# A change to a kernel

A Trainium2 kernel in raw Bass. Each change is traced through the code before it is run; then its result is given, and at the end why.

## The inputs

From the reference program:

~~~python
kernel_name = 'mk_decoder_postln_d1_seqx_r8_4dee4f'
~~~

The reference program's inputs, by name, type and shape:

~~~text
x: float32 [16, 56, 128]
ctx_768: float32 [16, 1500, 96]
L0_attn_in_proj_w: float32 [128, 288]
L0_attn_conv_w: float32 [4, 1, 288]
L0_attn_conv_b: float32 [288]
L0_attn_theta: float32 [1, 1, 32, 4, 4]
L0_attn_decay_slopes: float32 [28]
L0_attn_anchor_slopes: float32 [4]
L0_attn_score_scale: float32 [32]
L0_attn_deriv_logits: float32 [3]
L0_attn_norm_scale: float32 [32]
L0_attn_W_re: float32 [16, 4]
L0_attn_W_im: float32 [16, 4]
L0_attn_out_proj_w: float32 [128, 128]
L0_xattn_Wq: float32 [128, 128]
L0_xattn_bq: float32 [128]
L0_xattn_Wk: float32 [96, 128]
L0_xattn_bk: float32 [128]
L0_xattn_Wv: float32 [96, 128]
L0_xattn_bv: float32 [128]
L0_ffn_Wr: float32 [8, 128]
L0_ffn_br: float32 [8]
L0_ffn_W1: float32 [8, 512, 128]
L0_ffn_b1: float32 [8, 512]
L0_ffn_W2: float32 [8, 128, 512]
L0_ffn_b2: float32 [8, 128]
L0_ffn_gamma: float32 [128]
L0_ffn_beta: float32 [128]
~~~

## The kernel

This version passes the check below. Parts that the changes do not touch are left out, as marked.

~~~python
from contextlib import ExitStack
from math import log, pi, sqrt
import numpy as np
import concourse.bass as bass
from concourse import mybir
ALU = mybir.AluOpType
ACT = mybir.ActivationFunctionType
AX = mybir.AxisListType
F32 = mybir.dt.float32
F16 = mybir.dt.float16
U32 = mybir.dt.uint32
B, L, D = 16, 56, 128
K, H, M = 32, 4, 4
TAPS = 4
SK, DC = 1500, 96
E, F = 8, 512
T = B * L
HALVES = 2
HB = B // HALVES
HW = HB * L
PAIRS = B // 2
PT = 2 * L
PPH = PAIRS // HALVES
GAP = 64
GT = GAP + L
KP, KC = 125, 12
SN = 500
SB = SK // SN
FC = F // 128
HT = 128
WS = 16.0
# ... lines 32 to 40 stand in the diff
    at, n = {}, 0
    for name, width in names:
# ... lines 43 to 45 left out
class Own:
    def __init__(self, eng, sem):
        self.eng, self.sem, self.base, self.n = eng, sem, 0, 0
    def turn(self, base):
        self.base, self.n = base, 0
    def mark(self, ins):
        ins.then_inc(self.sem, 1)
        self.n += 1
        return self.base + self.n
    def need(self, value):
        self.eng.wait_ge(self.sem, value)
def decoder_kernel(nc, x_T, x_tok, ctx, ctx_T, first, conv_w, small, w_1, w_2, out):
    with ExitStack() as stack:
        def sb(name, shape, dt=F32):
            return stack.enter_context(nc.sbuf_tensor(name, shape, dt))
        def sem(name):
            return stack.enter_context(nc.semaphore(name))
        bank = stack.enter_context(nc.psum_tensor("bank", [128, 8, 512], F32))
        at1, n1 = places(FIRST)
# ... lines 65 to 76 stand in the diff
        time_w = sb("time_w", [128, L])
        reset = sb("reset", [128, M * HW])
        cst = sb("cst", [128, 4])
        sp = sb("sp", [128, 4])
# ... lines 81 to 108 stand in the diff
        qk_sb = sb("qk_sb", [DC + 1, PT])
        neg_max = sb("neg_max", [128, 1])
        u_sb = sb("u_sb", [GT, DC + 1])
        uT_sb = sb("uT_sb", [DC + 1, PT])
        rden = sb("rden", [PT, 1])
        res = sb("res", [PT, D])
        x2_now = sb("x2_now", [PT, D])
        stat = sb("stat", [PT, PAIRS, 6])
        mv = sb("mv", [PT, PAIRS, 2])
# ... lines 118 to 134 stand in the diff
        top = sb("top", [PT, PAIRS, 8])
        topi = sb("topi", [PT, PAIRS, 8], U32)
        topf = sb("topf", [PT, PAIRS, 2])
        tsm = sb("tsm", [PT, 6, PAIRS])
        rw = sb("rw", [PT, PAIRS, E])
        rws = sb("rws", [PT, PAIRS, E])
# ... lines 141 to 148 stand in the diff
        s_ctxT = [sem(f"ctxT_loaded_{s}") for s in range(2)]
        s_w = [sem(f"expert_weights_loaded_{s}") for s in range(4)]
        s_zero = sem("pads_set")
        s_cst = sem("constants_set")
# ... lines 153 to 159 stand in the diff
        s_sd = sem("small_dve")
        s_gate = sem("gate_read")
        s_phase = sem("phase_reduced")
        s_trig = sem("sines_done")
        s_turns = sem("whole_turns_done")
        s_poly = sem("weighted_polynomial_done")
        s_im = sem("sin_terms_done")
        s_sum = sem("sums_done")
        s_sq = sem("squares_done")
        s_blk = sem("group_weights_ready")
        s_y = sem("y_done")
# ... lines 171 to 179 left out
        s_x1T = sem("x1T_ready")
# ... lines 181 to 195 left out
        m_pad = sem("hidden_pads_set")
        mo_v = sem("vector_experts_own")
# ... lines 198 to 211 stand in the diff
                for j in range(2):
                    sp_.dma_start(ctxT_slot[0:DC, s, j, :], ctx_T[2 * i + j]).then_inc(s_ctxT[s], 16)
            def ctx_rows(i, s):
                for j in range(2):
                    sp_.dma_start(ctx_slot[:, s, j, :, 0:DC],
                                  ctx[2 * i + j]).then_inc(s_ctx[s], 16)
            def load_w(which, e, s):
                src = (w_1, w_2)[which][e]
                sp_.dma_start(w_raw[:, s, which, :], src).then_inc(s_w[2 * which + s], 16)
# ... lines 221 to 226 left out
            with sp_.Fori(0, PAIRS // 2 - 1) as t:
                for s in range(2):
                    sp_.wait_ge(a_s, 2 * t + s + 1)
                    ctx_pair(2 * t + s + 2, s)
                    sp_.wait_ge(a_pv, 2 * t + s + 1)
                    ctx_rows(2 * t + s + 2, s)
            with sp_.Fori(0, E // 2 - 1) as t:
                for s in range(2):
                    for which in range(2):
                        sp_.wait_ge(m_wl, 4 * t + 2 * s + 1 + which)
                        load_w(which, 2 * t + s + 2, s)
            for half in range(HALVES):
                w = slice(half * PPH, (half + 1) * PPH)
                sp_.wait_ge(f_out, half + 1)
                sp_.dma_start(out.rearrange("(i p) d -> p i d", p=PT)[:, w, :], x1[:, w, :]).then_inc(s_store, 16)
# ... lines 242 to 268 stand in the diff
                        j = n * M + m
# ... lines 270 to 287 stand in the diff
            def query_keys(i):
                pe.wait_ge(a_qsb, i + 1)
                pe.matmul(bank[0:DC + 1, 7, 128:128 + PT], par("w_k"), q_sb[:], start=True, stop=True).then_inc(a_qk, 1)
            def scores(i, s, turn):
                pe.wait_ge(a_qksb, i + 1)
                pe.wait_ge(s_ctxT[s], turn)
                for j, rows in ((0, GAP), (1, L)):
                    for n in range(SB):
                        mm = pe.matmul(bank[j * GAP:j * GAP + rows, n, 0:SN], qk_sb[:, j * L:j * L + rows],
                                       ctxT_slot[:, s, j, n * SN:(n + 1) * SN], start=True, stop=True)
                mm.then_inc(a_s, 1)
            def turn_weights(i):
                pe.wait_ge(a_exp, i + 1)
                for c in range(KC):
                    mm = pe.transpose(bank[0:KP, 3 + c // 4, (c % 4) * GT:(c % 4 + 1) * GT],
                                      exp_sb[:, c * KP:(c + 1) * KP], ident[0:GT, 0:GT])
                    if c % 4 == 3:
                        mm.then_inc(a_t, 1)
            def context_sum(i, s, turn, after_first):
# ... lines 307 to 310 left out
                for j, rows in ((0, GAP), (1, L)):
                    for c in range(KC):
                        mm = pe.matmul(bank[j * GAP:j * GAP + rows, 6, 0:DC + 1],
                                       expT_sb[:, c, j * GAP:j * GAP + rows], ctx_slot[:, s, j, c, :],
                                       start=(c == 0), stop=(c == KC - 1))
                mm.then_inc(a_pv, 1)
            def turn_sum(i):
                pe.wait_ge(a_u, i + 1)
                pe.transpose(bank[0:DC + 1, 7, 256:256 + GT], u_sb[:], ident[0:GT, 0:GT]).then_inc(a_ut, 1)
            def values(i):
                pe.wait_ge(a_utsb, i + 1)
                pe.matmul(bank[0:PT, 6, 128:128 + D + 1], uT_sb[:], w_v[:], start=True, stop=True).then_inc(a_r, 1)
            def turn_x2(i):
                pe.wait_ge(a_x2, i + 1)
                pe.transpose(bank[:, 7, 384:384 + PT], x2_now[:], ident[0:PT, 0:PT]).then_inc(a_x2t, 1)
            def attend_turn(i, s, ctx_now, ctxT_next, first=False, last=False):
# ... lines 327 to 333 left out
                if not first:
# ... lines 335 to 337 left out
                if not last:
                    if not first:
                        pe.wait_ge(a_utsb, i)
                    query_keys(i + 1)
                if not first:
                    values(i - 1)
                if not last:
# ... lines 345 to 355 stand in the diff
                attend_turn(2 * t + 2, 0, 32 * t + 32, 32 * t + 64)
            attend_turn(PAIRS - 1, 1, 16 * PAIRS, None, last=True)
# ... lines 358 to 362 left out
            def hidden(e, s, first=False):
                pe.wait_ge(m_wl, 2 * e + 1)
                for f in range(FC):
# ... lines 366 to 368 left out
                    for n, (w, x) in enumerate(((w1h, x2h), (w1h, x2l), (w1l, x2h))):
                        for c in range(HALVES):
                            mm = pe.matmul(bank[:, 2 * (f % 2) + c, 0:HW], w[:, s, fs],
                                           x[:, c * HW:(c + 1) * HW], start=(n == 0), stop=(n == 2))
                            if n == 2:
                                mm.then_inc(m_l1, 1)
            def outs(e, s):
                pe.wait_ge(m_wl, 2 * e + 2)
                pe.wait_ge(m_hl, 8 * e + 8)
                for half in range(HALVES):
                    pe.wait_ge(m_acc, 2 * e + 1 + half)
                    for j in range(PPH):
                        for f in range(FC):
                            for n, (h_, w_) in enumerate(((hh, w2h), (hh, w2l), (hl, w2h))):
                                mm = pe.matmul(bank[:, 4 + 2 * s + half, j * D:(j + 1) * D],
                                               h_[:, s, f, half * PPH + j, :], w_[:, s, f, :],
                                               start=(f == 0 and n == 0), stop=(f == FC - 1 and n == 2))
                    mm.then_inc(m_l2, 1)
            pe.wait_ge(a_x2T, PAIRS + 1)
            for i in range(PAIRS):
                mm = pe.matmul(bank[0:PT, 4, i * E:(i + 1) * E], x2T[:, i * PT:(i + 1) * PT], par("w_r"),
                               start=True, stop=True)
            mm.then_inc(m_log, 1)
# ... lines 392 to 394 left out
            for i in range(PAIRS):
                mm = pe.transpose(bank[0:E, 4 + i // PPH, (i % PPH) * PT:(i % PPH + 1) * PT], rw[:, i, :],
                                  ident[0:PT, 0:PT])
            mm.then_inc(m_rt, 1)
            pe.wait_ge(m_rwT, 1)
            for i in range(PAIRS):
                mm = pe.matmul(bank[0:PT, 6 + i // PPH, (i % PPH) * D:(i % PPH + 1) * D],
                               rwT[:, i * PT:(i + 1) * PT], par("b_2", E), start=True, stop=True)
            mm.then_inc(m_l2, 2)
# ... lines 404 to 412 left out
        def _(act):
            own = Own(act, own_a)
            act.preload_act_table_set("natural_log_exp_and_others")
            act.wait_ge(s_sd, 1)
            nc.scalar.activation(sp[:, 1:2], sp[:, 0:1], ACT.Exp, scale=-1.0).then_inc(s_sp, 1)
            nc.scalar.activation(dsm[:, 4:7], dsm[:, 0:3], ACT.Exp).then_inc(s_sp, 1)
            act.wait_ge(s_sp, 1)
            act.wait_ge(s_cst, 1)
            nc.scalar.activation(sp[:, 2:3], sp[:, 1:2], ACT.Ln, bias=cst[:, C_ONE:C_ONE + 1]).then_inc(s_sp, 1)
# ... lines 422 to 451 stand in the diff
                    if c:
                        act.wait_ge(s_ss, c)
                    w = slice(n * M * HW, (n + 1) * M * HW)
                    nc.scalar.activation(squares[:, w], sums[:, w], ACT.Square).then_inc(s_sq, 1)
            def factor(c):
                act.wait_ge(s_v, c + 1)
                a = own.mark(nc.scalar.activation(sc[:, c, :], sc[:, c, :], ACT.Ln, scale=2.0 ** -V_DOWN))
                own.need(a)
                nc.scalar.activation(sc[:, c, :], sc[:, c, :], ACT.Exp, scale=-0.5,
                                     bias=cst[:, C_FACTOR:C_FACTOR + 1]).then_inc(s_f, 1)
            def inv_std(own_, var, tmp, to, done):
# ... lines 463 to 483 stand in the diff
                nc.scalar.activation(q_sb[:], bank[:, 7, 0:PT], ACT.Identity, bias=qbias[:],
                                     scale=1.0 / sqrt(D)).then_inc(a_qsb, 1)
            def attend_turn(i, first=False, last=False):
                act.wait_ge(a_max, i + 1)
                nc.scalar.activation(exp_sb.rearrange("q (n k) -> q n k", n=SB), bank[0:GT, 0:SB, 0:SN], ACT.Exp,
                                     bias=neg_max[0:GT, :]).then_inc(a_exp, 1)
# ... lines 490 to 492 left out
                nc.scalar.copy(expT_sb[:, 0:4, :], bank[0:KP, 3, 0:4 * GT].rearrange("p (c q) -> p c q", c=4)
                               ).then_inc(a_et, 1)
                if not first:
                    after_sum(i - 1)
            def after_sum(i):
                act.wait_ge(a_ut, i + 1)
                nc.scalar.copy(uT_sb[:].rearrange("d (j l) -> d j l", j=2),
                               bank[0:DC + 1, 7, 256:256 + 2 * GAP].rearrange("d (j l) -> d j l", j=2)[:, :, 0:L]
                               ).then_inc(a_utsb, 1)
                act.wait_ge(a_res, i + 1)
# ... lines 503 to 508 stand in the diff
                attend_turn(2 * t + 1)
                attend_turn(2 * t + 2)
# ... lines 511 to 513 left out
            def relu(e, s, first=False):
                nc.scalar.copy(b1_now[:, s, :], b1_at(e)).then_inc(m_b1, 1)
                for f in range(FC):
                    for c in range(HALVES):
# ... lines 518 to 523 left out
                        nc.scalar.activation(hh[:, s, f, c * PPH:(c + 1) * PPH, 0:PT], bank[:, g % 4, 0:HW]
                                             .rearrange("p (j t) -> p j t", j=PPH), ACT.Relu, scale=1.0 / WS,
                                             bias=b1_now[:, s, f:f + 1])
                        if not (first and g < 4):
                            act.wait_ge(m_hl, 8 * e + g - 3)
                        nc.scalar.activation(hid[:, g % 4, :], bank[:, g % 4, 0:HW], ACT.Relu, scale=1.0 / WS,
                                             bias=b1_now[:, s, f:f + 1]).then_inc(m_relu, 1)
# ... lines 531 to 534 left out
            nc.scalar.activation(tsm[:, 1, :], tsm[:, 0, :], ACT.Exp).then_inc(m_e, 1)
            relu(0, 0, first=True)
            act.wait_ge(m_rt, 1)
            nc.scalar.copy(rwT[:].rearrange("e (h t) -> e h t", h=2), bank[0:E, 4:6, 0:HW]).then_inc(m_rwT, 1)
# ... lines 539 to 547 left out
        def _(dve):
# ... lines 549 to 551 left out
            ones = own.mark(V.memset(w_v[:, D:D + 1], 0.0))
            V.memset(cst[:, C_EPS:C_EPS + 1], LN_EPS)
            V.memset(cst[:, C_HALFPI:C_HALFPI + 1], pi / 2)
            V.memset(cst[:, C_FACTOR:C_FACTOR + 1], -0.5 * V_DOWN * log(2.0) - log(2.0))
            V.memset(cst[:, C_ONE:C_ONE + 1], 1.0).then_inc(s_cst, 1)
# ... lines 557 to 567 stand in the diff
            V.tensor_scalar(dsm[:, 0:3], par("deriv"), dsm[:, 3:4], None, ALU.subtract).then_inc(s_sd, 1)
            own.mark(V.tensor_scalar(theta_t[:], par("theta"), 1.0 / (2 * pi), None, ALU.mult))
            dve.wait_ge(s_sp, 3)
            a = own.mark(V.scalar_tensor_tensor(sp[:, 3:4], par("slope"), 0.0, sp[:, 2:3], ALU.max, ALU.add))
            own.need(a)
            V.tensor_scalar(sp[:, 3:4], sp[:, 3:4], -1.0, None, ALU.mult).then_inc(s_sd, 1)
            V.tensor_tensor(sbias[:], par("conv_b")[:, 2:3], par("score_scale"), ALU.mult).then_inc(s_sd, 1)
            V.tensor_scalar(qbias[:], par("b_q"), 1.0 / sqrt(D), None, ALU.mult).then_inc(s_sd, 1)
            a = own.mark(V.tensor_reduce(dsm[:, 7:8], dsm[:, 4:7], AX.X, ALU.add))
            own.need(a)
            a = own.mark(V.reciprocal(dsm[:, 7:8], dsm[:, 7:8]))
            own.need(a)
# ... lines 580 to 585 stand in the diff
            own.need(a)
            for j in range(2 * M):
                ins = V.tensor_tensor(w_blk[:, j, :].rearrange("p (k h) -> p k h", k=K),
                                      w_rin[:, j, :].unsqueeze(1).broadcast_to([128, K, H]),
# ... lines 590 to 631 stand in the diff
                a = own.mark(V.tensor_scalar(sc[:, c, :], sums[:, 2 * W:2 * W + HW], 1e-4, sqrt(LN_EPS),
                                             ALU.max, ALU.mult))
                own.need(a)
                return own.mark(V.tensor_tensor(sc[:, c, :], sc[:, c, :], sc[:, c, :], ALU.mult))
            def split(which, e, s, turn, own_):
                raw = w_raw[:, s, which, :]
                high, low = ((w1h[:, s, :], w1l[:, s, :]),
                             (w2h[:, s].rearrange("p f d -> p (f d)"), w2l[:, s].rearrange("p f d -> p (f d)")))[which]
                dve.wait_ge(s_w[2 * which + s], turn)
# ... lines 641 to 669 stand in the diff
                                             .rearrange("p (j d) -> p j d", j=PPH), xtok[:, w, :], ALU.add))
# ... lines 671 to 673 left out
                own.need(a)
# ... lines 675 to 686 stand in the diff
                dve.wait_ge(a_qk, i + 1)
                V.tensor_copy(qk_sb[:], bank[0:DC + 1, 7, 128:128 + PT]).then_inc(a_qksb, 1)
            def maximum(i):
                dve.wait_ge(a_s, i + 1)
                V.tensor_reduce(neg_max[0:GT, :], bank[0:GT, 0:SB, 0:SN], AX.XY, ALU.max,
                                negate=True).then_inc(a_max, 1)
            def x2T_copy(i):
                dve.wait_ge(a_x2t, i + 1)
                V.tensor_copy(x2T[:, bass.ds(i * PT, PT)], bank[:, 7, 384:384 + PT]).then_inc(a_x2T, 1)
            def sum_copy(i):
                dve.wait_ge(a_pv, i + 1)
                V.tensor_copy(u_sb[:], bank[0:GT, 6, 0:DC + 1]).then_inc(a_u, 1)
# ... lines 699 to 703 left out
            def attended(i, second):
# ... lines 705 to 718 left out
                V.tensor_scalar(x2_now[:], res[:], mv[:, 0, 0:1], rstd[:, 0:1], ALU.subtract,
                                ALU.mult).then_inc(a_x2, 1)
            def attend_turn(i, first=False, second=False, last=False):
                maximum(i)
                if not first and not second:
                    x2T_copy(i - 2)
                if not first:
                    sum_copy(i - 1)
                turned_copy(i)
                if not last:
                    query_keys(i + 1)
# ... lines 730 to 735 stand in the diff
                loop.turn(6 * t - 3)
# ... lines 737 to 745 left out
            def hidden_low(e, s):
                for f in range(FC):
                    for c in range(HALVES):
# ... lines 749 to 751 left out
                        V.tensor_tensor(hl[:, s, f, w, 0:PT], hid[:, g % 4, :].rearrange("p (j t) -> p j t", j=PPH),
                                        hh[:, s, f, w, 0:PT], ALU.subtract).then_inc(m_hl, 1)
            def add_outs(e, s):
                for half in range(HALVES):
                    dve.wait_ge(m_l2, 2 * e + half + 3)
                    dve.wait_ge(m_acc, 2 * e + half + 3)
                    for j in range(PPH):
                        i = half * PPH + j
                        wt = rws[:, i, bass.ds(e, 1)]
                        ins = V.scalar_tensor_tensor(acc[:, i, :], bank[0:PT, 4 + 2 * s + half, j * D:(j + 1) * D],
                                                     wt, acc[:, i, :], ALU.mult, ALU.add)
                    ins.then_inc(m_acc, 1)
# ... lines 764 to 773 left out
            V.tensor_tensor(tsm[:, 0, :], top[:, :, 1], top[:, :, 0], ALU.subtract).then_inc(m_e, 1)
# ... lines 775 to 793 left out
            V.tensor_scalar(rws[:], rw[:], 1.0 / WS, None, ALU.mult).then_inc(m_rw, 1)
# ... lines 795 to 800 left out
            ins.then_inc(m_acc, 4)
# ... lines 802 to 818 left out
            for n in range(2):
                for half in range(HALVES):
# ... lines 821 to 825 left out
                    for j in range(half * PPH, (half + 1) * PPH):
                        ins = V.bn_aggr(mv[:, j, :], stat[:, j, :])
                    ins.then_inc(f_var, 1)
                for half in range(HALVES):
# ... lines 830 to 832 left out
                    for j in range(half * PPH, (half + 1) * PPH):
                        ins = V.tensor_scalar(to[:, j, :], acc[:, j, :], mv[:, j, 0:1], rstd[:, j:j + 1],
                                              ALU.subtract, ALU.mult)
                    if n:
                        ins.then_inc(f_out, 1)
# ... lines 838 to 845 left out
                    a = own.mark(V.tensor_tensor(acc[:, w, :], acc[:, w, :], x2b[:, w, :], ALU.add))
                    own.need(a)
        @block.gpsimd
        def _(pool):
            own = Own(pool, own_g)
            G = nc.gpsimd
            G.memset(xpad[:, :, 0:TAPS - 1], 0.0).then_inc(s_zero, 1)
            for s in range(2):
                a = own.mark(G.memset(ctx_slot[:, s, :, :, DC:DC + 1], 1.0))
            own.need(a)
            G.memset(ctxT_slot[DC:DC + 1], 1.0).then_inc(s_ones, 1)
# ... lines 857 to 878 stand in the diff
                pool.wait_ge(a_x2, i + 1)
                G.tensor_copy(x2[:, bass.ds(i, 1), :].rearrange("p i d -> p (i d)"), x2_now[:]).then_inc(a_x2s, 1)
                pool.wait_ge(a_x2T, i + 2)
                xs = bass.ds(i * PT, PT)
                a = loop.mark(G.tensor_copy(x2h[:, xs], x2T[:, xs]))
                loop.need(a)
                G.tensor_tensor(x2l[:, xs], x2T[:, xs], x2h[:, xs], ALU.subtract).then_inc(a_x2s, 1)
            with pool.Fori(0, PAIRS) as i:
# ... lines 887 to 893 stand in the diff
    return nc
def kernel(x, ctx_768, L0_attn_in_proj_w, L0_attn_conv_w, L0_attn_conv_b, L0_attn_theta, L0_attn_decay_slopes,
# ... lines 896 to 901 left out
    def f32(a):
        return np.asarray(a)
    def rows(a):
        return np.broadcast_to(f32(a).reshape(1, -1), (128, f32(a).size))
    def pad(a):
        a = f32(a)
        return np.concatenate([a, np.zeros((128 - a.shape[0], a.shape[1]), a.dtype)])
    x = f32(x)
    w_in, cw, cb = f32(L0_attn_in_proj_w), f32(L0_attn_conv_w).reshape(TAPS, -1), f32(L0_attn_conv_b).reshape(1, -1)
    w_in, cw, cb = (np.concatenate([a[:, :2 * D], np.repeat(a[:, 2 * D:], H, axis=1)], axis=1) for a in (w_in, cw, cb))
    group = np.arange(128) // H
    pos = np.arange(L)
    dist = np.where((np.arange(128) < H * (K - 4))[:, None], (L - 1 - pos)[None], pos[None]).astype(np.float32)
# ... lines 915 to 920 stand in the diff
        "score_scale": np.repeat(f32(L0_attn_score_scale), H)[:, None],
        "deriv": rows(L0_attn_deriv_logits),
        "norm_scale": np.tile(ns, (K, 1)),
        "w_ri": np.tile(w_ri.reshape(H, 2 * M * H), (K, 1)),
        "group_mask": (group[:, None] == group[None]).astype(np.float32),
        "ident": np.eye(128, dtype=np.float32),
        "w_out": f32(L0_attn_out_proj_w),
        "w_q": f32(L0_xattn_Wq),
        "b_q": f32(L0_xattn_bq)[:, None],
        "w_k": np.concatenate([f32(L0_xattn_Wk), f32(L0_xattn_bk)[None]]).T,
# ... lines 931 to 934 left out
        "beta": rows(L0_ffn_beta),
        "b_1": f32(L0_ffn_b1).reshape(E * FC, 128).T,
        "b_2": pad(L0_ffn_b2),
        "iota": rows(np.arange(E, dtype=np.float32)),
    }
    ctx = f32(ctx_768)
    arrays = {
        "x_T": x.reshape(T, D).T,
# ... lines 943 to 950 stand in the diff
    }
    arrays = {name: np.ascontiguousarray(a) for name, a in arrays.items()}
# ... lines 953 to 955 left out
    out = nc.dram_tensor("out", (T, D), F32, kind="ExternalOutput").ap()
    decoder_kernel(nc, *args, out)
    ran = run_bass_kernel_spmd(nc, [arrays], core_ids=[0])
    return ran.results[0]["out"].reshape(B, L, D)
~~~

## The check

Each version is built for the chip and then run in the instruction-level simulator with its race detector on. The run must end, and the outputs must be finite and agree with the reference within bounds. A version can fail by a data race, a semaphore race, a deadlock, NaN or inf, wrong values, a read of memory that it has not written, or a refusal by the build. The simulator fills memory that was never written with NaN and refuses most reads of bytes that still belong to an earlier tile. The race detector takes semaphore waits and drains, with what follows from them, as order. Queue order serves between TensorE's matmuls and transposes, except in the row-tile case below; on another engine it does not order a compute instruction's write after an earlier compute instruction's read, whatever the distance. It also counts as data races, when nothing orders them, two engines on one PSUM bank and 32-partition quadrant, reads included; two matmuls from different row tiles of one tiling mode into one bank and quadrant; and two Pool instructions in which different Q7 cores both read or both write the same 16 partitions, the cores being counted from each operand's start partition. A wait on an engine's compute instruction covers its earlier compute instructions. Most reads of SBUF or PSUM bytes last written under another tensor's name are refused, padding included.

## Change 1, to the kernel above

~~~diff
--- before.py
+++ after.py
@@ -32,9 +32,8 @@
 MAGIC = 1.5 * 2.0 ** 23
 LN_EPS = 1e-5
 V_DOWN = 20
-FIRST = [("w_in", 3 * D), ("conv_b", 3)]
-SMALL = [("theta", M), ("slope", 1), ("dist", L), ("score_scale", 1), ("deriv", 3), ("norm_scale", 2 * M),
-         ("w_ri", 2 * M * H), ("group_mask", D), ("ident", D), ("w_out", D), ("w_q", D), ("b_q", 1),
+FIRST = [("w_in", 3 * D), ("conv_b", 3), ("theta", M), ("slope", 1), ("dist", L), ("score_scale", 1), ("deriv", 3)]
+SMALL = [("norm_scale", 2 * M), ("w_ri", 2 * M * H), ("group_mask", D), ("ident", D), ("w_out", D), ("w_q", D), ("b_q", 1),
          ("w_k", DC + 1), ("w_v", D), ("w_r", E), ("b_r", E), ("gamma", D), ("beta", D), ("b_1", E * FC),
          ("b_2", D), ("iota", E)]
 def places(names):
@@ -65,12 +64,12 @@
         at2, n2 = places(SMALL)
         first_sb = sb("first_sb", [128, n1])
         small_sb = sb("small_sb", [128, n2])
-        convw_sb = sb("convw_sb", [128, TAPS, 3 * D])
+        convw_sb = sb("convw_sb", [128, 3, TAPS, D])
         def par(name, rows=128):
             a, b = at1[name] if name in at1 else at2[name]
             return (first_sb if name in at1 else small_sb)[0:rows, a:b]
         ident = par("ident")
-        w_conv = sb("w_conv", [128, TAPS, 3 * D])
+        w_conv = sb("w_conv", [128, 3, TAPS, D])
         w_blk = sb("w_blk", [128, 2 * M, D])
         w_rin = sb("w_rin", [128, 2 * M, H])
         w_v = sb("w_v", [DC + 1, D + 1])
@@ -81,28 +80,32 @@
         dsm = sb("dsm", [128, 12])
         theta_t = sb("theta_t", [128, M])
         sbias = sb("sbias", [128, 1])
-        gbias = sb("gbias", [128, 1])
         qbias = sb("qbias", [128, 1])
         xpad = sb("xpad", [128, B, L + TAPS - 1])
         xtok = sb("xtok", [PT, PAIRS, D])
         x1 = sb("x1", [PT, PAIRS, D])
         x1T = sb("x1T", [128, T])
-        x2 = sb("x2", [PT, PAIRS, D])
-        x2T = sb("x2T", [128, T])
-        x2h = sb("x2h", [128, T], F16)
-        x2l = sb("x2l", [128, T], F16)
+        rows_late = sb("rows_late", [128, 2 * PAIRS * D])
+        x2 = rows_late[0:PT, 0:PAIRS * D].rearrange("p (i d) -> p i d", i=PAIRS)
+        x2b = rows_late[0:PT, PAIRS * D:].rearrange("p (i d) -> p i d", i=PAIRS)
+        turned_late = sb("turned_late", [128, 2 * T])
+        x2T = turned_late[:, 0:T]
+        x2h = turned_late[:, T:T + T // 2].bitcast(F16)
+        x2l = turned_late[:, T + T // 2:].bitcast(F16)
         xv = sb("xv", [128, HALVES, HW])
         xg = sb("xg", [128, HALVES, HW])
         sc = sb("sc", [128, HALVES, HW])
         gate = sb("gate", [128, HALVES, HW])
-        q0 = sb("q0", [128, HW])
-        ph = sb("ph", [128, M, HW])
-        pc = sb("pc", [128, M, HW])
+        ph_0 = sb("ph_0", [128, M, HW])
+        pc_0 = sb("pc_0", [128, M, HW])
+        ph = [ph_0[:], turned_late[:, 0:M * HW].rearrange("p (m w) -> p m w", m=M)]
+        pc = [pc_0[:], rows_late[:, 0:M * HW].rearrange("p (m w) -> p m w", m=M)]
         work = max((2 * M + 1) * HW, FC * PAIRS * HT)
         terms = sb("terms", [128, work])
         sums = sb("sums", [128, work])
         squares = sb("squares", [128, 2 * M * HW])
         y_gated = sb("y_gated", [128, HALVES, HW])
+        poly = [sb("poly_0", [128, HW])[:], y_gated[:, 1, :]]
         ctx_slot = sb("ctx_slot", [KP, 2, 2, KC, DC + 1])
         ctxT_slot = sb("ctxT_slot", [DC + 1, 2, 2, SK])
         q_sb = sb("q_sb", [128, PT])
@@ -118,17 +121,16 @@
         lnv = sb("lnv", [PT, PAIRS])
         rstd = sb("rstd", [PT, PAIRS])
         exp_sb = squares[0:GT, 0:SK]
-        expT_sb = ph[0:KP].rearrange("p m w -> p (m w)")[:, 0:KC * GT].rearrange("p (c q) -> p c q", c=KC)
+        expT_sb = ph_0[0:KP].rearrange("p m w -> p (m w)")[:, 0:KC * GT].rearrange("p (c q) -> p c q", c=KC)
         w_raw = sb("w_raw", [128, 2, 2, F])
         w1h = sb("w1h", [128, 2, F], F16)
         w1l = sb("w1l", [128, 2, F], F16)
         w2h = sb("w2h", [128, 2, FC, D], F16)
         w2l = sb("w2l", [128, 2, FC, D], F16)
-        hid = pc[:]
+        hid = pc_0[:]
         nh = 2 * FC * PAIRS * HT
         hh = terms[:, 0:nh // 2].bitcast(F16).rearrange("p (s f j t) -> p s f j t", s=2, f=FC, j=PAIRS)
         hl = sums[:, 0:nh // 2].bitcast(F16).rearrange("p (s f j t) -> p s f j t", s=2, f=FC, j=PAIRS)
-        x2b = sb("x2b", [PT, PAIRS, D])
         carrier = sb("carrier", [128, 1])
         b1_now = sb("b1_now", [128, 2, FC])
         logit = sb("logit", [PT, PAIRS, E])
@@ -141,8 +143,8 @@
         rwT = sb("rwT", [E, T])
         acc = xtok
         s_in = sem("first_params_loaded")
-        s_cw = sem("conv_weights_loaded")
-        s_xT = sem("x_transposed_loaded")
+        s_cw = [sem(f"conv_weights_loaded_{g}") for g in range(3)]
+        s_xT = [sem(f"x_transposed_loaded_{c}") for c in range(HALVES)]
         s_par = sem("small_params_loaded")
         s_xtok = sem("x_tokens_loaded")
         s_ctx = [sem(f"ctx_loaded_{s}") for s in range(2)]
@@ -153,7 +155,8 @@
         s_ones = sem("context_ones_set")
         s_convw = sem("conv_folded")
         s_z = sem("z_done")
-        s_zact = sem("z_read")
+        s_xv = sem("values_read")
+        s_sc = sem("scores_read")
         s_score = sem("score_clipped")
         s_p = sem("score_exp")
         s_sp = sem("small_act")
@@ -198,14 +201,24 @@
         f_var, f_rstd, f_out = sem("final_variance_ready"), sem("final_rstd_ready"), sem("final_ready")
         s_store = sem("stored")
         block = stack.enter_context(nc.Block())
-        Y_BANK, SS_BANK, O_BANK, T_BANK = (6, 0), (7, 1), (2, 3), (5, 4)
+        VALUE, GATE, SCORE = range(3)
+        Z_ORDER = [(c, g) for g in (VALUE, SCORE, GATE) for c in range(HALVES)]
+        Z = {cg: n for n, cg in enumerate(Z_ORDER)}
+        Y_BANK, SS_BANK, O_BANK, T_BANK = (6, 4), (7, 5), (3, 3), (6, 4)
         C_EPS, C_HALFPI, C_FACTOR, C_ONE = range(4)
         @block.sync
         def _(sp_):
             sp_.dma_start(first_sb[:], first).then_inc(s_in, 16)
-            sp_.dma_start(convw_sb[:].rearrange("p k n -> p (k n)"), conv_w.partition_broadcast(128)).then_inc(s_cw, 16)
+            def taps(g):
+                sp_.dma_start(convw_sb[:, g].rearrange("p k n -> p (k n)"),
+                              conv_w[g * TAPS * D:(g + 1) * TAPS * D].partition_broadcast(128)).then_inc(s_cw[g], 16)
+            taps(VALUE)
             sp_.wait_ge(s_zero, 1)
-            sp_.dma_start(xpad[:, :, TAPS - 1:], x_T.rearrange("p (b l) -> p b l", b=B)).then_inc(s_xT, 16)
+            for c in range(HALVES):
+                sp_.dma_start(xpad[:, c * HB:(c + 1) * HB, TAPS - 1:],
+                              x_T.rearrange("p (b l) -> p b l", b=B)[:, c * HB:(c + 1) * HB]).then_inc(s_xT[c], 16)
+            taps(SCORE)
+            taps(GATE)
             sp_.dma_start(small_sb[:], small).then_inc(s_par, 16)
             sp_.dma_start(xtok[:], x_tok.rearrange("(i p) d -> p i d", p=PT)).then_inc(s_xtok, 16)
             def ctx_pair(i, s):
@@ -242,27 +255,26 @@
             sp_.wait_ge(s_store, 16 * HALVES)
         @block.tensor
         def _(pe):
-            def project(c):
-                for g in range(3):
-                    for k in range(TAPS):
-                        mm = pe.matmul(bank[:, 3 * c + g, 0:HW], w_conv[:, k, g * D:(g + 1) * D],
-                                       xpad[:, HB * c:HB * (c + 1), k:k + L], start=(k == 0), stop=(k == TAPS - 1))
-                    mm.then_inc(s_z, 1)
-            pe.wait_ge(s_xT, 16)
-            pe.wait_ge(s_convw, 1)
-            project(0)
-            project(1)
-            for c in range(HALVES):
+            for n, (c, g) in enumerate(Z_ORDER):
+                if g == VALUE:
+                    pe.wait_ge(s_xT[c], 16)
+                pe.wait_ge(s_convw, n // HALVES + 1)
+                for k in range(TAPS):
+                    mm = pe.matmul(bank[:, Z[c, g], 0:HW], w_conv[:, g, k, :],
+                                   xpad[:, HB * c:HB * (c + 1), k:k + L], start=(k == 0), stop=(k == TAPS - 1))
+                mm.then_inc(s_z, 1)
+            def group_sums(c):
                 pe.wait_ge(s_blk, 1)
                 for n in range(2):
                     pe.wait_ge(s_sum, 3 * c + 1 + n)
                     if c and n == 0:
-                        pe.wait_ge(s_zact, 3)
+                        pe.wait_ge(s_gate, 2)
                     for m in range(M):
                         j = n * M + m
                         mm = pe.matmul(bank[:, Y_BANK[c], 0:HW], w_blk[:, j, :], sums[:, j * HW:(j + 1) * HW],
                                        start=(j == 0), stop=(j == 2 * M - 1))
-                mm.then_inc(s_y, 1)
+                    mm.then_inc(s_y, 1)
+            def group_squares(c):
                 for n in range(2):
                     pe.wait_ge(s_sq, 2 * c + 1 + n)
                     for m in range(M):
@@ -270,18 +282,24 @@
                         mm = pe.matmul(bank[:, SS_BANK[c], 0:HW], par("group_mask"),
                                        squares[:, j * HW:(j + 1) * HW], start=(j == 0), stop=(j == 2 * M - 1))
                 mm.then_inc(s_ss, 1)
-            for c in range(HALVES):
+            def project_out(c):
                 pe.wait_ge(s_yg, c + 1)
                 for j in range(PPH):
                     mm = pe.matmul(bank[0:PT, O_BANK[c], j * D:(j + 1) * D], y_gated[:, c, j * PT:(j + 1) * PT],
                                    par("w_out"), start=True, stop=True)
                 mm.then_inc(s_o, 1)
-            for c in range(HALVES):
+            def turn_x1(c):
                 pe.wait_ge(s_x1, c + 1)
                 for j in range(PPH):
                     mm = pe.transpose(bank[:, T_BANK[c], j * PT:(j + 1) * PT], x1[:, c * PPH + j, :],
                                       ident[0:PT, 0:PT])
                 mm.then_inc(s_x1t, 1)
+            group_sums(0)
+            group_squares(0)
+            group_sums(1)
+            project_out(0)
+            group_squares(1)
+            turn_x1(0)
             def query(i):
                 pe.matmul(bank[:, 7, 0:PT], par("w_q"), x1T[:, bass.ds(i * PT, PT)],
                           start=True, stop=True).then_inc(a_q, 1)
@@ -345,11 +363,14 @@
                     scores(i + 1, 1 - s, ctxT_next)
                 if not first:
                     turn_x2(i - 1)
+            pe.wait_ge(s_x1T, 1)
+            query(0)
+            project_out(1)
+            query_keys(0)
+            pe.wait_ge(s_ones, 1)
+            scores(0, 0, 32)
+            turn_x1(1)
             pe.wait_ge(s_x1T, 2)
-            pe.wait_ge(s_ones, 1)
-            query(0)
-            query_keys(0)
-            scores(0, 0, 32)
             attend_turn(0, 0, None, 32, first=True)
             with pe.Fori(0, PAIRS // 2 - 1) as t:
                 attend_turn(2 * t + 1, 1, 32 * t + 32, 32 * t + 64)
@@ -422,30 +443,31 @@
             act.wait_ge(s_sd, 2)
             nc.scalar.activation(time_w[:], par("dist"), ACT.Exp, scale=sp[:, 3:4]).then_inc(s_sp, 1)
             act.wait_ge(s_in, 16)
-            for c in range(HALVES):
-                act.wait_ge(s_z, 3 * c + 1)
-                nc.scalar.activation(xv[:, c, :], bank[:, 3 * c, 0:HW], ACT.Identity,
-                                     bias=par("conv_b")[:, 0:1]).then_inc(s_zact, 1)
-                act.wait_ge(s_z, 3 * c + 2)
-                gr = own.mark(nc.scalar.activation(xg[:, c, :], bank[:, 3 * c + 1, 0:HW], ACT.Identity,
+            def read_values(c):
+                act.wait_ge(s_z, Z[c, VALUE] + 1)
+                nc.scalar.activation(xv[:, c, :], bank[:, Z[c, VALUE], 0:HW], ACT.Identity,
+                                     bias=par("conv_b")[:, 0:1]).then_inc(s_xv, 1)
+            def read_scores(c):
+                act.wait_ge(s_z, Z[c, SCORE] + 1)
+                act.wait_ge(s_sd, 3)
+                nc.scalar.activation(sc[:, c, :], bank[:, Z[c, SCORE], 0:HW], ACT.Identity, bias=sbias[:],
+                                     scale=par("score_scale")).then_inc(s_sc, 1)
+            def exponentials(c):
+                act.wait_ge(s_score, c + 1)
+                nc.scalar.activation(sc[:, c, :], sc[:, c, :], ACT.Exp).then_inc(s_p, 1)
+            def read_gates(c):
+                act.wait_ge(s_z, Z[c, GATE] + 1)
+                gr = own.mark(nc.scalar.activation(xg[:, c, :], bank[:, Z[c, GATE], 0:HW], ACT.Identity,
                                                    bias=par("conv_b")[:, 1:2]))
-                act.wait_ge(s_z, 3 * c + 3)
-                act.wait_ge(s_sd, 3)
-                nc.scalar.activation(sc[:, c, :], bank[:, 3 * c + 2, 0:HW], ACT.Identity, bias=sbias[:],
-                                     scale=par("score_scale")).then_inc(s_zact, 2)
                 own.need(gr)
                 nc.scalar.activation(gate[:, c, :], xg[:, c, :], ACT.Tanh, scale=0.5).then_inc(s_gate, 1)
-                act.wait_ge(s_score, c + 1)
-                nc.scalar.activation(sc[:, c, :], sc[:, c, :], ACT.Exp).then_inc(s_p, 1)
             def sines(c):
                 act.wait_ge(s_phase, c + 1)
-                if c:
-                    act.wait_ge(s_sum, 3 * c - 2)
-                a = own.mark(nc.scalar.activation(pc[:], ph[:], ACT.Abs))
+                a = own.mark(nc.scalar.activation(pc[c], ph[c], ACT.Abs))
                 own.need(a)
-                nc.scalar.activation(pc[:], pc[:], ACT.Sin, scale=-1.0,
+                nc.scalar.activation(pc[c], pc[c], ACT.Sin, scale=-1.0,
                                      bias=cst[:, C_HALFPI:C_HALFPI + 1]).then_inc(s_trig, 1)
-                nc.scalar.activation(ph[:], ph[:], ACT.Sin).then_inc(s_trig, 1)
+                nc.scalar.activation(ph[c], ph[c], ACT.Sin).then_inc(s_trig, 1)
             def square(c):
                 for n in range(2):
                     act.wait_ge(s_sum, 3 * c + 1 + n)
@@ -463,21 +485,31 @@
                 a = own_.mark(nc.scalar.activation(tmp, var, ACT.Ln, bias=cst[0:PT, C_EPS:C_EPS + 1]))
                 own_.need(a)
                 nc.scalar.activation(to, tmp, ACT.Exp, scale=-0.5).then_inc(done, 1)
-            act.preload_act_table_set("trig_and_small")
-            sines(0)
-            square(0)
-            sines(1)
-            square(1)
-            act.preload_act_table_set("natural_log_exp_and_others")
-            factor(0)
-            factor(1)
-            for c in range(HALVES):
+            def mix_inv_std(c):
                 w = slice(c * PPH, (c + 1) * PPH)
                 act.wait_ge(s_var, c + 1)
                 inv_std(own, mv[:, w, 1], lnv[:, w], rstd[:, w], s_rstd)
-            for c in range(HALVES):
+            def x1T_copy(c):
                 act.wait_ge(s_x1t, c + 1)
                 nc.scalar.copy(x1T[:, c * HW:(c + 1) * HW], bank[:, T_BANK[c], 0:HW]).then_inc(s_x1T, 1)
+            read_values(0)
+            read_values(1)
+            read_scores(0)
+            exponentials(0)
+            act.preload_act_table_set("trig_and_small")
+            read_scores(1)
+            sines(0)
+            sines(1)
+            exponentials(1)
+            read_gates(0)
+            read_gates(1)
+            square(0)
+            act.preload_act_table_set("natural_log_exp_and_others")
+            square(1)
+            factor(0)
+            mix_inv_std(0)
+            factor(1)
+            x1T_copy(0)
             loop = Own(act, loop_a)
             def queries(i):
                 act.wait_ge(a_q, i + 1)
@@ -503,6 +535,8 @@
                 inv_std(loop, mv[:, 0, 1:2], lnv[:, 0:1], rstd[:, 0:1], a_rstd)
             act.wait_ge(s_sd, 4)
             queries(0)
+            mix_inv_std(1)
+            x1T_copy(1)
             attend_turn(0, first=True)
             with act.Fori(0, PAIRS // 2 - 1) as t:
                 loop.turn(2 * t)
@@ -557,11 +591,12 @@
             own.need(ones)
             own.mark(V.memset(reset[:].rearrange("p (n l) -> p n l", l=L)[:, :, 0:1], 0.0))
             own.mark(V.memset(w_v[DC:DC + 1, D:D + 1], 1.0))
+            def fold(g):
+                dve.wait_ge(s_cw[g], 16)
+                V.tensor_tensor(w_conv[:, g], par("w_in")[:, g * D:(g + 1) * D].unsqueeze(1)
+                                .broadcast_to([128, TAPS, D]), convw_sb[:, g], ALU.mult).then_inc(s_convw, 1)
             dve.wait_ge(s_in, 16)
-            dve.wait_ge(s_cw, 16)
-            V.tensor_tensor(w_conv[:], par("w_in").unsqueeze(1).broadcast_to([128, TAPS, 3 * D]), convw_sb[:],
-                            ALU.mult).then_inc(s_convw, 1)
-            dve.wait_ge(s_par, 16)
+            fold(VALUE)
             own.mark(V.scalar_tensor_tensor(sp[:, 0:1], par("slope"), -1.0, par("slope"), ALU.mult, ALU.max))
             a = own.mark(V.tensor_reduce(dsm[:, 3:4], par("deriv"), AX.X, ALU.max))
             own.need(a)
@@ -580,6 +615,9 @@
             a = own.mark(V.tensor_scalar(dsm[:, 8:11], dsm[:, 4:7], dsm[:, 7:8], None, ALU.mult))
             own.need(a)
             a = own.mark(V.tensor_scalar(dsm[:, 11:12], dsm[:, 10:11], -1.0, None, ALU.mult))
+            fold(SCORE)
+            fold(GATE)
+            dve.wait_ge(s_par, 16)
             a = own.mark(V.tensor_copy(w_v[:, 0:D], par("w_v", DC + 1)))
             a = own.mark(V.tensor_tensor(w_rin[:], par("w_ri").rearrange("p (j h) -> p j h", j=2 * M),
                                          par("norm_scale").unsqueeze(2).broadcast_to([128, 2 * M, H]), ALU.mult))
@@ -590,42 +628,47 @@
                                       par("group_mask").rearrange("p (k h) -> p k h", k=K), ALU.mult)
             ins.then_inc(s_blk, 1)
             W = M * HW
+            def clip(c):
+                dve.wait_ge(s_sc, c + 1)
+                V.tensor_scalar(sc[:, c, :], sc[:, c, :], 20.0, -20.0, ALU.min, ALU.max).then_inc(s_score, 1)
             def gates(c):
-                dve.wait_ge(s_zact, 3 * c + 3)
-                V.tensor_scalar(sc[:, c, :], sc[:, c, :], 20.0, -20.0, ALU.min, ALU.max).then_inc(s_score, 1)
                 dve.wait_ge(s_gate, c + 1)
                 own.mark(V.scalar_tensor_tensor(gate[:, c, :], gate[:, c, :], 1.0, xg[:, c, :], ALU.add, ALU.mult))
             def weights(c):
                 pw = terms[:, 2 * W:2 * W + HW]
-                a = own.mark(V.tensor_scalar(q0[:], xv[:, c, :], dsm[:, 11:12], dsm[:, 9:10], ALU.mult, ALU.add))
+                q0 = poly[c]
+                a = own.mark(V.tensor_scalar(q0, xv[:, c, :], dsm[:, 11:12], dsm[:, 9:10], ALU.mult, ALU.add))
                 own.need(a)
-                a = own.mark(V.tensor_tensor(q0[:], q0[:], xv[:, c, :], ALU.mult))
+                a = own.mark(V.tensor_tensor(q0, q0, xv[:, c, :], ALU.mult))
                 dve.wait_ge(s_p, c + 1)
                 dve.wait_ge(s_sp, 4)
                 b = own.mark(V.tensor_tensor(pw.rearrange("p (b l) -> p b l", b=HB),
                                              sc[:, c, :].rearrange("p (b l) -> p b l", b=HB),
                                              time_w[:].unsqueeze(1).broadcast_to([128, HB, L]), ALU.mult))
                 own.need(b)
-                V.scalar_tensor_tensor(q0[:], q0[:], dsm[:, 8:9], pw, ALU.add, ALU.mult).then_inc(s_poly, 1)
+                V.scalar_tensor_tensor(q0, q0, dsm[:, 8:9], pw, ALU.add, ALU.mult).then_inc(s_poly, 1)
             def phases(c):
                 dve.wait_ge(s_turns, c + 1)
                 for m in range(M):
-                    a = own.mark(V.scalar_tensor_tensor(ph[:, m, :], xv[:, c, :], par("theta")[:, m:m + 1],
-                                                        ph[:, m, :], ALU.mult, ALU.subtract))
+                    a = own.mark(V.scalar_tensor_tensor(ph[c][:, m, :], xv[:, c, :], par("theta")[:, m:m + 1],
+                                                        ph[c][:, m, :], ALU.mult, ALU.subtract))
                 own.need(a)
-                V.tensor_scalar(ph[:], ph[:], 3.1415925, -3.1415925, ALU.min, ALU.max).then_inc(s_phase, 1)
+                V.tensor_scalar(ph[c], ph[c], 3.1415925, -3.1415925, ALU.min, ALU.max).then_inc(s_phase, 1)
             def run_sums(c):
                 dve.wait_ge(s_trig, 2 * c + 1)
-                a = own.mark(V.tensor_tensor(terms[:, 0:W].rearrange("p (m w) -> p m w", m=M), pc[:],
-                                             q0[:].unsqueeze(1).broadcast_to([128, M, HW]), ALU.mult))
+                a = own.mark(V.tensor_tensor(terms[:, 0:W].rearrange("p (m w) -> p m w", m=M), pc[c],
+                                             poly[c].unsqueeze(1).broadcast_to([128, M, HW]), ALU.mult))
                 own.need(a)
                 if c:
-                    dve.wait_ge(s_y, c)
-                    dve.wait_ge(s_sq, 2 * c)
+                    dve.wait_ge(s_y, 2 * c - 1)
+                    dve.wait_ge(s_sq, 2 * c - 1)
                 V.tensor_tensor_scan(sums[:, 0:W], reset[:], terms[:, 0:W], 0.0, ALU.mult, ALU.add).then_inc(s_sum, 1)
                 b = own.mark(V.tensor_tensor_scan(sums[:, 2 * W:2 * W + HW], reset[:, 0:HW],
                                                   terms[:, 2 * W:2 * W + HW], 0.0, ALU.mult, ALU.add))
                 dve.wait_ge(s_im, c + 1)
+                if c:
+                    dve.wait_ge(s_y, 2 * c)
+                    dve.wait_ge(s_sq, 2 * c)
                 V.tensor_tensor_scan(sums[:, W:2 * W], reset[:], terms[:, W:2 * W], 0.0, ALU.mult,
                                      ALU.add).then_inc(s_sum, 2)
                 own.need(b)
@@ -641,29 +684,17 @@
                 a = own_.mark(V.tensor_scalar(high, raw, WS, None, ALU.mult))
                 own_.need(a)
                 V.scalar_tensor_tensor(low, raw, WS, high, ALU.mult, ALU.subtract).then_inc(m_wl, 1)
-            gates(0)
-            gates(1)
-            weights(0)
-            phases(0)
-            dens = [run_sums(0)]
-            weights(1)
-            phases(1)
-            dens.append(run_sums(1))
-            split(0, 0, 0, 16, own)
-            split(1, 0, 0, 16, own)
-            split(0, 1, 1, 16, own)
-            for c in range(HALVES):
+            def variance(c):
                 dve.wait_ge(s_ss, c + 1)
                 own.need(dens[c])
                 V.scalar_tensor_tensor(sc[:, c, :], bank[:, SS_BANK[c], 0:HW], 1.0 / (2 * H * M), sc[:, c, :],
                                        ALU.mult, ALU.add).then_inc(s_v, 1)
-            for c in range(HALVES):
+            def gated(c):
                 dve.wait_ge(s_f, c + 1)
                 a = own.mark(V.tensor_tensor(gate[:, c, :], gate[:, c, :], sc[:, c, :], ALU.mult))
                 own.need(a)
                 V.tensor_tensor(y_gated[:, c, :], bank[:, Y_BANK[c], 0:HW], gate[:, c, :], ALU.mult).then_inc(s_yg, 1)
-            dve.wait_ge(s_xtok, 16)
-            for c in range(HALVES):
+            def mixed(c):
                 w = slice(c * PPH, (c + 1) * PPH)
                 dve.wait_ge(s_o, c + 1)
                 a = own.mark(V.tensor_tensor(x1[:, w, :], bank[0:PT, O_BANK[c], 0:PPH * D]
@@ -675,12 +706,32 @@
                 for j in range(c * PPH, (c + 1) * PPH):
                     ins = V.bn_aggr(mv[:, j, :], stat[:, j, :])
                 ins.then_inc(s_var, 1)
-            for c in range(HALVES):
+            def mixed_norm(c):
                 dve.wait_ge(s_rstd, c + 1)
                 for j in range(c * PPH, (c + 1) * PPH):
                     ins = V.tensor_scalar(x1[:, j, :], x1[:, j, :], mv[:, j, 0:1], rstd[:, j:j + 1],
                                           ALU.subtract, ALU.mult)
                 ins.then_inc(s_x1, 1)
+            clip(0)
+            phases(0)
+            weights(0)
+            clip(1)
+            phases(1)
+            dens = [run_sums(0)]
+            weights(1)
+            dens.append(run_sums(1))
+            gates(0)
+            gates(1)
+            dve.wait_ge(s_xtok, 16)
+            variance(0)
+            split(0, 0, 0, 16, own)
+            gated(0)
+            split(1, 0, 0, 16, own)
+            split(0, 1, 1, 16, own)
+            mixed(0)
+            mixed_norm(0)
+            variance(1)
+            gated(1)
             V.memset(carrier[:], 0.0).then_inc(a_x2T, 1)
             loop = Own(dve, loop_v)
             def query_keys(i):
@@ -730,6 +781,8 @@
                 if not first:
                     attended(i - 1, not second)
             query_keys(0)
+            mixed(1)
+            mixed_norm(1)
             attend_turn(0, first=True)
             attend_turn(1, second=True)
             with dve.Fori(1, PAIRS // 2 - 1) as t:
@@ -857,22 +910,21 @@
             pool.wait_ge(s_ones, 1)
             pool.wait_ge(s_cst, 1)
             for c in range(HALVES):
-                pool.wait_ge(s_zact, 3 * c + 1)
+                pool.wait_ge(s_xv, c + 1)
                 pool.wait_ge(s_sd, 2)
-                if c:
-                    pool.wait_ge(s_im, c)
                 for m in range(M):
-                    a = own.mark(G.tensor_scalar(ph[:, m, :], xv[:, c, :], theta_t[:, m:m + 1], MAGIC,
+                    a = own.mark(G.tensor_scalar(ph[c][:, m, :], xv[:, c, :], theta_t[:, m:m + 1], MAGIC,
                                                  ALU.mult, ALU.add))
                 own.need(a)
-                G.tensor_scalar(ph[:], ph[:], -MAGIC, 2 * pi, ALU.add, ALU.mult).then_inc(s_turns, 1)
+                G.tensor_scalar(ph[c], ph[c], -MAGIC, 2 * pi, ALU.add, ALU.mult).then_inc(s_turns, 1)
+            for c in range(HALVES):
                 pool.wait_ge(s_trig, 2 * c + 2)
                 pool.wait_ge(s_poly, c + 1)
                 if c:
                     pool.wait_ge(s_sum, 3 * c)
                 W = M * HW
-                ins = G.tensor_tensor(terms[:, W:2 * W].rearrange("p (m w) -> p m w", m=M), ph[:],
-                                      q0[:].unsqueeze(1).broadcast_to([128, M, HW]), ALU.mult)
+                ins = G.tensor_tensor(terms[:, W:2 * W].rearrange("p (m w) -> p m w", m=M), ph[c],
+                                      poly[c].unsqueeze(1).broadcast_to([128, M, HW]), ALU.mult)
                 ins.then_inc(s_im, 1)
             loop = Own(pool, loop_g)
             def keep(i):
@@ -887,7 +939,7 @@
                 loop.turn(i)
                 keep(i)
             pool.wait_ge(a_x2s, 2 * PAIRS)
-            G.tensor_tensor(x2b[:], x2[:], par("beta", PT).unsqueeze(1).broadcast_to([PT, PAIRS, D]),
+            G.tensor_tensor(x2b, x2, par("beta", PT).unsqueeze(1).broadcast_to([PT, PAIRS, D]),
                             ALU.add).then_inc(m_x2b, 1)
             for x in (hh, hl):
                 G.memset(x.rearrange("p s f j t -> p (s f j) t")[:, :, PT:HT], 0.0).then_inc(m_pad, 1)
@@ -915,6 +967,8 @@
     w_ri = np.concatenate([f32(L0_attn_W_re).reshape(H, M, H), f32(L0_attn_W_im).reshape(H, M, H)], axis=1)
     ns = f32(L0_attn_norm_scale).reshape(2, H, M).transpose(1, 0, 2).reshape(H, 2 * M)
     small = {
+        "w_in": w_in,
+        "conv_b": cb.reshape(3, 128).T,
         "theta": f32(L0_attn_theta).reshape(128, M),
         "slope": np.repeat(np.concatenate([f32(L0_attn_decay_slopes), f32(L0_attn_anchor_slopes)]), H)[:, None],
         "dist": dist,
@@ -943,8 +997,8 @@
         "x_tok": x.reshape(T, D),
         "ctx": ctx.reshape(B, KP, KC, DC),
         "ctx_T": ctx.reshape(B, KP, KC, DC).transpose(0, 3, 2, 1).reshape(B, DC, SK),
-        "first": np.concatenate([w_in, cb.reshape(3, 128).T], axis=1),
-        "conv_w": cw.reshape(-1),
+        "first": np.concatenate([small[name] for name, _ in FIRST], axis=1),
+        "conv_w": cw.reshape(TAPS, 3, D).transpose(1, 0, 2).reshape(-1),
         "small": np.concatenate([small[name] for name, _ in SMALL], axis=1),
         "w_1": f32(L0_ffn_W1).transpose(0, 2, 1),
         "w_2": f32(L0_ffn_W2).reshape(E, D, FC, 128).transpose(0, 3, 2, 1).reshape(E, 128, FC * D),
~~~

### Trace

1. Hunks in order.
- FIRST/SMALL: five small parameters move into `first_sb`.
- `convw_sb` and `w_conv` become [128, 3, TAPS, D].
- `x2`, `x2b`, `pc[1]` share `rows_late`. `x2T`, `x2h`, `x2l`, `ph[1]` share `turned_late`. `poly[1]` is `y_gated[:, 1, :]`.
- `expT_sb` and `hid` move to `ph_0` and `pc_0`.
- `s_cw` and `s_xT` become lists; `s_zact` becomes `s_xv` and `s_sc`.
- New bank maps; loads split by group and half.
- PE: projections in `Z_ORDER`, later stages interleaved, `s_y` raised twice per half, half 1's tail placed after the start of attention.
- ACT, DVE, Pool: matching reorders.
- Host: `first` and `conv_w` arrays repacked.

2. Host layout. `cw.reshape(TAPS, 3, D).transpose(1, 0, 2)` puts group g at g*512 to (g+1)*512, tap-major, which is the slice `taps(g)` loads. `fold(g)` multiplies w_in columns g*128..g*128+127 over the taps. VALUE, GATE, SCORE = 0, 1, 2 keeps the old roles. `first` is concatenated by FIRST, and the dictionary gains `w_in` and `conv_b`. Values agree.

3. Space. Removed: x2 4096, x2b 4096, x2T 3584, x2h 1792, x2l 1792 = 15360 bytes. Added: rows_late 2048*4 = 8192 and turned_late 1792*4 = 7168, again 15360. `poly_0` replaces `q0`; ph and pc stay double only through the shared buffers. No growth. M*HW = 1792 fits both; x2h occupies 448 words, hence 896 fp16.

4. Loads and projection. Are the pads and weights ready? Sync waits `s_zero` before the xpad DMAs, and PE waits `s_xT[c]` at n = 0 and 1. Waits on `s_convw` are 1,1,2,2,3,3, matching folds VALUE, SCORE, GATE. Each of these loads has its own semaphore, as the Trainium skill's DMA page advises for DMAs in flight together. Z gives banks V 0,1; S 2,3; G 4,5. ACT waits s_z 1,2,3,4,5,6 for these. Each reads a bank that PE has left.

5. Early parameters. DVE waits `s_in` before `fold(VALUE)` and then reads slope, deriv, theta and score_scale, all now in `first_sb`. ACT's `dist` read follows `s_sd` 2, which follows that wait. `s_par` is waited before w_v, w_ri and group_mask. PE's later reads of small_sb follow `s_blk`. Closed.

6. First-stage cycle? ACT: values 0,1, scores 0, `exponentials(0)` needs s_score 1. DVE: `clip(0)`, `phases(0)` (s_turns 1, Pool needing s_xv 1), `weights(0)` (s_p 1), `clip(1)` (s_sc 2, ACT's next read), `phases(1)`. ACT then runs `sines(0)`, `sines(1)` on s_phase 1, 2, and `exponentials(1)` on s_score 2. DVE's `run_sums(0)` needs s_trig 1 and s_im 1; Pool needs s_trig 2 and s_poly 1. `weights(1)` needs s_p 2, already issued ahead without a need on run_sums. No cycle.

7. Reuse of terms and sums. `weights(1)` overwrites pw at terms[:, 2W:]; its last c = 0 reader is the scan b, and `own.need(b)` ran in `run_sums(0)`. The same need covers the scan of terms[:, 0:W]. Pool's c = 1 product waits `s_sum` 3, reached only after the imaginary scan (1 then +2).
For sums[:, 0:W], c = 1 waits s_y 1 and s_sq 1: the n = 0 matmuls and Square. For sums[:, W:2W] it waits s_y 2 and s_sq 2 before the write. sums[:, 2W:] was read by the op that `own.need(a)` covers. ACT reaches `square(0)` after the gate reads, which need only s_z 5 and 6, so DVE can be waiting there without a cycle. `square(1)` waits s_ss 1, which covers PE's reads of squares.

8. Does losing `if c: pool.wait_ge(s_im, c)` and `act.wait_ge(s_sum, 3 * c - 2)` uncover a reuse? Half 1 now has `ph[1]`, `pc[1]`, `poly[1]`, so half 0's bytes are not touched. Abs reads ph[c], and `own.need(a)` precedes both Sin writes. Closed.

9. Banks of the middle stage.
- `group_sums(1)` writes bank 4, once Z[0, GATE]; it waits s_gate 2, and each Tanh follows `own.need(gr)`, so both gate reads are complete. `group_squares(1)` on bank 5 is covered too.
- `project_out(0)` writes bank 3, once Z[1, SCORE]; s_yg 1 follows s_f 1, an ACT instruction later than `read_scores(1)`.
- `turn_x1(0)` writes bank 6 after s_x1 1, which is later on DVE than `gated(0)`'s read.
- `variance(1)` waits s_ss 2, so `gated(1)` finds bank 4 complete, since the matmuls of `group_sums(1)` are earlier on PE.

10. Middle-stage waits. DVE: gates, variance 0, gated 0, mixed 0, mixed_norm 0, variance 1, gated 1. ACT: square 1, factor 0, mix_inv_std 0, factor 1, x1T_copy 0. PE: sums 1, project 0, squares 1, turn 0. factor(0) needs s_v 1; project 0 needs s_yg 1; mix_inv_std(0) needs s_var 1 from mixed 0; mixed_norm 0 needs s_rstd 1; factor(1) needs s_v 2, issued after that; turn 0 needs s_x1 1. Every wait points at work already reachable. The gate values written by `gates` return to DVE ordered through s_v and s_f.

11. Half 1 inside attention's start. PE: query(0) reads x1T[:, 0:112], inside half 0's 448 columns, after s_x1T 1. It writes bank 7, whose SS data `variance(0)` read earlier in the chain. `project_out(1)` rewrites bank 3 after s_yg 2; `mixed(0)`'s read precedes `gated(1)` on DVE. `query_keys(0)` waits a_qsb 1, so ACT's bank 7 read is over. `scores(0)` writes banks 0 to 2 while DVE's `mixed(1)` may read bank 3: different banks. `turn_x1(1)` writes bank 4 after s_x1 2, behind `gated(1)`.
DVE's query_keys needs a_qk 1, issued before; its mixed(1) needs s_o 2, before query_keys on PE. ACT does queries(0), mix_inv_std(1), x1T_copy(1). PE's `pe.wait_ge(s_x1T, 2)` then orders turn_weights on banks 3 to 5 behind `mixed(1)` and x1T_copy(1). No collision or cycle.

12. Shared late buffers. Pool's last read of `ph[1]` raises s_im 2, waited by DVE in `run_sums(1)`; DVE's later `a_x2` and `a_x2T` are waited by Pool before it writes x2 and x2h, so even a Pool write after its own read has a semaphore path. DVE's `pc[1]` read precedes that too. DVE's x2T write follows its s_im wait. `gated(1)` overwrites `poly[1]` after the DVE product (`own.need(a)`) and Pool's product (s_im 2). Every view carries one tensor name per buffer, and all x2 reads follow x2 writes at the same name. Pool operands on these buffers start at partition 0, so core ownership matches.
exp_sb over squares is written after a_max, which lies behind `group_squares(1)` on PE through a_s. expT_sb over ph_0 follows Pool's first product through s_im.

13. Tables. `exponentials(1)` is Exp after `preload_act_table_set("trig_and_small")`, followed by Tanh. Does a wrong set stay active? The Trainium skill's ScalarE page states that a missing function gives wrong values silently, but that a pass normally puts a load before each activation needing one. What the preload call does to that is not printed; this is residual uncertainty, not a finding.

14. Forecast: no fault was found. The riskiest new access is Pool and DVE reusing `turned_late` after `ph[1]`, closed by `dve.wait_ge(s_im, c + 1)` followed by the `a_x2` chain. The interleaved bank 3 and 4 uses close by s_yg, s_gate and s_x1T. A pass is expected, with the table preload and the omitted lines as remaining doubt.

Verdict before the run: it passes the check (chance of passing: 88 in 100).

### Result

The version read memory that it had not written, or went out of bounds.

~~~text
RuntimeError: Attempt to read data for sbuf tensor small_sb (id: 7) accessed memory that's uninitialized
~~~

## Trying a fix

The message says that an instruction read `small_sb` before anything had been written there. The change puts `slope`, `deriv`, `theta`, `score_scale` and `dist` into FIRST, but leaves `b_q` in SMALL. It also moves `dve.wait_ge(s_par, 16)` from the head of the parameter work to after `fold(GATE)`. The `qbias` instruction stays in between, so it reads `par("b_q")` from `small_sb` with only `s_in` and `s_cw` waited for, while sync issues the `small` load after every conv and x load. The moved wait set the fault off; step 5 missed this reader. The repair can place the read behind `s_par`. Moving the instruction keeps both layouts and the early start. Every other printed reader of `small_sb` follows that wait or a chain from it.

~~~diff
--- before.py
+++ after.py
@@ -608,5 +608,4 @@
             V.tensor_scalar(sp[:, 3:4], sp[:, 3:4], -1.0, None, ALU.mult).then_inc(s_sd, 1)
             V.tensor_tensor(sbias[:], par("conv_b")[:, 2:3], par("score_scale"), ALU.mult).then_inc(s_sd, 1)
-            V.tensor_scalar(qbias[:], par("b_q"), 1.0 / sqrt(D), None, ALU.mult).then_inc(s_sd, 1)
             a = own.mark(V.tensor_reduce(dsm[:, 7:8], dsm[:, 4:7], AX.X, ALU.add))
             own.need(a)
@@ -619,4 +618,5 @@
             fold(GATE)
             dve.wait_ge(s_par, 16)
+            V.tensor_scalar(qbias[:], par("b_q"), 1.0 / sqrt(D), None, ALU.mult).then_inc(s_sd, 1)
             a = own.mark(V.tensor_copy(w_v[:, 0:D], par("w_v", DC + 1)))
             a = own.mark(V.tensor_tensor(w_rin[:], par("w_ri").rearrange("p (j h) -> p j h", j=2 * M),
~~~

The `b_q` read now follows the full count of the small load. It still gives the fourth `s_sd` increment: the printed ACT waits for 1, 2 and 3 are met before it, and only `queries(0)` needs 4. No buffer or count changes, and the small load depends on no DVE work beyond `s_zero`, so no cycle appears. The remaining risk is a second fault in the reordered stages that the early stop hid. Chance of passing: 84 in 100.

The patched version failed with a data race.

~~~text
RaceCondition: Single-core race (core 0)
READ(y_gated) without proper synchronization with prior op WRITE(y_gated) which is DVE instruction #59, but this READ is only synchronized with DVE instructions through #58.
Prior Instruction I-1621 : DVE TensorScalarPtr wait:S[vector_own]>=32 out=[dt.float32@y_gated_set+448:[[896, 128], [1, 448]]] in=[dt.float32@y_gated_set+448:[[896, 128], [1, 448]], dt.float32@dsm_set+8:[[12, 128], [1, 1]], dt.float32@terms_set+3584:[[4096, 128], [1, 448]]] op0=AluOpType.add reverse0=False op1=AluOpType.mult reverse1=False apply_transpose=False is_tensor_scalar_addr=False is_scalar_tensor_tensor=True is_tensor_tensor_scan=False negate_second_output=False  update:S[weighted_polynomial_done]++1
[cut]
~~~

### A second try, on top of the first

The run shows the first fault gone; a second, which it hid, now appears. The prior write is the last instruction of `weights(1)`: it writes `poly[1]`, which is `y_gated[:, 1, :]`, element offset 448 with row 896, and raises `s_poly`. The reader's line is cut, but the next DVE reader is the cosine product of `run_sums(1)`. Before it DVE waits only for `s_trig` 3, which leads back to `phases(1)`, older than the write; so DVE #59 is uncovered. Formerly `phases(1)` stood between `weights(1)` and `run_sums(1)`, and its `own.need(a)` covered the write. The change moved it ahead. Half 0 is still covered by `phases(1)` before `run_sums(0)`, and Pool's product waits for `s_poly` itself. The repair can have DVE wait for that increment; in `run_sums` it serves both halves and keeps the new order.

~~~diff
--- before.py
+++ after.py
@@ -657,4 +657,5 @@
             def run_sums(c):
                 dve.wait_ge(s_trig, 2 * c + 1)
+                dve.wait_ge(s_poly, c + 1)
                 a = own.mark(V.tensor_tensor(terms[:, 0:W].rearrange("p (m w) -> p m w", m=M), pc[c],
                                              poly[c].unsqueeze(1).broadcast_to([128, M, HW]), ALU.mult))
~~~

`weights(c)` raises `s_poly` to c + 1 before `run_sums(c)` on DVE, so the wait is always reachable and covers the write. The second increment comes after DVE's wait for the first in half 0, so no semaphore race appears. Other reordered DVE reads, such as `gate` through `s_v` and `s_f` and the `terms` scans through `own.need`, have an order. A third hidden fault, in the attention overlap or left-out lines, remains possible. Chance of passing: 82 in 100.

The patched version passed the check.

The runs confirm both halves: moving `qbias` exposed the race, and the `s_poly` wait then passed, though not on a chip. The patch cures both faults and keeps the reordering of the stages; its only surplus is the half-0 wait, which `phases(1)` already makes redundant. Moving `b_q` to FIRST was another place. Corrections: "only `s_in` and `s_cw`" omits `s_sp` 3; "every conv and x load" includes `xtok`, issued after `small`; `s_zero` is Pool's, not "DVE work".

## Why change 1 failed

Two rules decide the case. A parameter may be read only after the DMA that carries it has landed, and a Vector read of what an earlier Vector instruction wrote needs a wait, or a drain, that covers the write. The first comes from the first message and the code; the second comes from the race report and from the Trainium skill's VectorE page. Before the change, the early `s_par` wait protected the query bias, and `weights(c)` before `phases(c)` protected the polynomial.

A chip is exposed to the first fault too: the Trainium skill's DMA page says that only the full semaphore count means the data landed, so a stale query bias could be used (not run).

The trace in hindsight. Step 5 went wrong: "`s_par` is waited before w_v, w_ri and group_mask ... Closed." It listed the reads after the moved wait, not every `par(...)` left above it. The printed qbias line and `("b_q", 1)` in SMALL would have shown the early read.

Steps 6 to 8 and step 12 missed the second fault. They checked cycles and the reuse of buffers, but not whether DVE's read of `poly[1]` was ordered after DVE's own write. Step 14's "no fault was found" is therefore false on both counts.

To carry over. When the wait for a load moves down, look up every read left above its new place and check that none takes its bytes from that load. When producer stages are reordered, recheck which wait used to cover each same-engine read-after-write.
